# A change to a kernel

A Trainium2 kernel in raw Bass. Each change is traced through the code before it is run; then its result is given, and at the end why.

## The inputs

From the reference program:

~~~python
kernel_name = 'mk_gnn_ffn_d4_gnn_r16_923d71'
~~~

The reference program's inputs, by name, type and shape:

~~~text
x: float32 [625, 512]
src: int32 [10000]
dst: int32 [10000]
edge_attr_128: float32 [10000, 128]
node_vec1: float32 [625, 1]
L0_gnn_eps: float32 []
L0_gnn_W1: float32 [512, 1024]
L0_gnn_b1: float32 [1024]
L0_gnn_g1: float32 [1024]
L0_gnn_be1: float32 [1024]
L0_gnn_W2: float32 [1024, 512]
L0_gnn_b2: float32 [512]
L0_gnn_g2: float32 [512]
L0_gnn_be2: float32 [512]
L0_ffn_router_w: float32 [512, 8]
L0_ffn_w1: float32 [8, 512, 128]
L0_ffn_b1: float32 [8, 128]
L0_ffn_w2: float32 [8, 128, 512]
L0_ffn_b2: float32 [8, 512]
L0_ffn_gamma: float32 [8, 512]
L0_ffn_beta: float32 [8, 512]
L1_gnn_We: float32 [3, 128, 512]
L1_gnn_be: float32 [3, 512]
L1_gnn_eps: float32 [3]
L1_gnn_W1: float32 [3, 512, 512]
L1_gnn_b1: float32 [3, 512]
L1_gnn_W2: float32 [3, 512, 512]
L1_gnn_b2: float32 [3, 512]
L1_gnn_gamma: float32 [3, 512]
L1_gnn_beta: float32 [3, 512]
L1_gnn_Wf: float32 [512, 512]
L1_gnn_bf: float32 [512]
L1_ffn_w_gating: float32 [512, 6]
L1_ffn_gamma: float32 [512]
L1_ffn_w1: float32 [6, 512, 128]
L1_ffn_w2: float32 [6, 128, 512]
L2_gnn_f_w1: float32 [64, 16]
L2_gnn_f_b1: float32 [16]
L2_gnn_f_w2: float32 [16, 16]
L2_gnn_f_b2: float32 [16]
L2_gnn_s1_w: float32 [4, 16, 512]
L2_gnn_s1_b: float32 [4, 512]
L2_gnn_b1_w: float32 [4, 16, 512]
L2_gnn_b1_b: float32 [4, 512]
L2_gnn_wq: float32 [4, 512, 512]
L2_gnn_bq: float32 [4, 512]
L2_gnn_wk: float32 [4, 512, 512]
L2_gnn_bk: float32 [4, 512]
L2_gnn_wv: float32 [4, 512, 512]
L2_gnn_bv: float32 [4, 512]
L2_gnn_wo: float32 [4, 512, 512]
L2_gnn_bo: float32 [4, 512]
L2_gnn_s2_w: float32 [4, 16, 512]
L2_gnn_s2_b: float32 [4, 512]
L2_gnn_b2_w: float32 [4, 16, 512]
L2_gnn_b2_b: float32 [4, 512]
L2_gnn_m_w1: float32 [4, 512, 512]
L2_gnn_m_b1: float32 [4, 512]
L2_gnn_m_w2: float32 [4, 512, 512]
L2_gnn_m_b2: float32 [4, 512]
L2_ffn_router_w: float32 [64, 512]
L2_ffn_bias_corr: float32 [64]
L2_ffn_Wg: float32 [64, 512, 160]
L2_ffn_Wu: float32 [64, 512, 160]
L2_ffn_Wd: float32 [64, 160, 512]
L2_ffn_sWg: float32 [512, 512]
L2_ffn_sWu: float32 [512, 512]
L2_ffn_sWd: float32 [512, 512]
L3_gnn_W1: float32 [512, 512]
L3_gnn_b1: float32 [512]
L3_gnn_W2: float32 [512, 512]
L3_gnn_b2: float32 [512]
L3_ffn_gate_w: float32 [512, 8]
L3_ffn_gate_b: float32 [8]
L3_ffn_w1: float32 [8, 512, 1024]
L3_ffn_b1: float32 [8, 1024]
L3_ffn_w2: float32 [8, 1024, 512]
L3_ffn_b2: float32 [8, 512]
~~~

## The kernel

This version passes the check below. Parts that the changes do not touch are left out, as marked.

~~~python
import concourse.bass as bass
from concourse import mybir
from contextlib import ExitStack
F32 = mybir.dt.float32
BF16 = mybir.dt.bfloat16
I32 = mybir.dt.int32
U32 = mybir.dt.uint32
ALU = mybir.AluOpType
ACT = mybir.ActivationFunctionType
AX = mybir.AxisListType
N, E, D = 625, 10000, 512
R = 125
T = N // R
EC = E // R
HF = 313
NP = 2 * HF
KD = D // 128
NSLOT = 84
# ... lines 19 to 24 left out
    def mark(self, ins):
        ins.then_inc(self.sem, 1)
        self.n += 1
    def wait(self):
        self.engine.wait_ge(self.sem, self.n)
    def link(self, ins):
        self.mark(ins)
        self.wait()
class Ring:
    def __init__(self, readers, sems, slots):
        self.readers, self.sems, self.slots = readers, sems, slots
    def slot(self, j):
        return j % self.slots
# ... lines 38 to 45 left out
def halves(columns):
    return columns.rearrange("p (a n) -> p a n", a=2)
def matmul_rows(nc, out, lhs, rhs, nk):
    for k in range(nk):
        last = nc.tensor.matmul(out, lhs(k), rhs(k), start=(k == 0), stop=(k == nk - 1))
    return last
# ... lines 52 to 65 left out
def layer_norm_dve(nc, dve, b, chain, s, src, dst, eps_col=0, pre=None):
# ... lines 67 to 75 left out
    for t in range(T):
        nc.vector.tensor_scalar(dst[:, t, :], src[:, t, :], b.mv[0:R, t, 0:1], b.rstd[0:R, t:t + 1],
                                ALU.subtract, ALU.mult).then_inc(s["xn_ready"], 1)
def layer_norm_act(nc, act, b, s, eps):
    act.wait_ge(s["stats_ready"], 1)
    nc.scalar.activation(b.std[0:R, 0:T], b.var[0:R, 0:T], ACT.Sqrt, bias=eps).then_inc(s["std_ready"], 1)
def transposes_pe(nc, pe, b, s, src, ready, banks=(6, 7), identity=None):
    for t in range(T):
        if ready is not None:
            pe.wait_ge(ready, t + 1)
        if t >= 2:
            pe.wait_ge(s["xt_ready"], t - 1)
        for k in range(KD):
            last = nc.tensor.transpose(b.ps[:, banks[t % 2], k * R:(k + 1) * R],
                                       src[:, t, k * 128:(k + 1) * 128], b.ident[0:R, 0:R])
        last.then_inc(s["transposed"], 1)
def transposes_act(nc, act, b, s, dst, banks=(6, 7)):
    for t in range(T):
        act.wait_ge(s["transposed"], t + 1)
        nc.scalar.activation(dst[:, :, t * R:(t + 1) * R],
                             b.ps[:, banks[t % 2], 0:KD * R].rearrange("p (k n) -> p k n", k=KD),
                             ACT.Copy).then_inc(s["xt_ready"], 1)
# ... lines 98 to 125 left out
def gather_attributes(nc, pool, p, b, A, slots):
    for t in slots:
        if t >= GATHER_RING:
            pool.wait_ge(p.attr_in[t % GATHER_RING], 16 * (t // GATHER_RING))
        nc.gpsimd.indirect_dma_start(raw_slot(b, t), None, A["edge_attr_128"],
                                     bass.IndirectOffsetOnAxis(ap=b.slot_edge[:, t:t + 1], axis=0))\
            .then_inc(p.attr_in[t % GATHER_RING], 16)
def edges_block(nc, p, b, A):
# ... lines 134 to 138 left out
    p.g0_weights, p.f0_rows, p.f0_w1, p.f0_w2, p.f0_gamma = p.sems("g0_weights", "f0_rows", "f0_w1_in", "f0_w2_in",
                                                                  "f0_gamma_in")
    G, NG, NB = 10, EC // 10, T
    KR, RG, RR, LG = 6, 4, 3, 4
    groups = NSLOT // RG
    qt = b.QT[:, :, :].rearrange("p k n -> p (k n)")
    hf = b.H[:, :, :].rearrange("p t d -> p (t d)")
    def chunk(g):
        at = 8192 + 3968 * (g % 2)
        return (b.W[0:R, at:at + 128 * G].rearrange("p (j n) -> p j n", j=G),
                b.W[0:R, at + 128 * G:at + (128 + NSLOT) * G].rearrange("p (j n) -> p j n", j=G),
                b.W[0:R, at + 2128:at + 2128 + 2 * NSLOT * G].rearrange("p (j f n) -> p j f n", j=G, f=2))
    key_hot = [hf[:, 320 * u:320 * (u + 1)].bitcast(BF16) for u in range(KR)]
    zeros = hf[0:1, 1920:2176].bitcast(BF16)
# ... lines 153 to 162 stand in the diff
            sp.dma_start(b.idx_int[0:R, 0, :], A["src"]).then_inc(s["idx_in"], 16)
            sp.dma_start(b.idx_int[0:R, 1, :], A["dst"]).then_inc(s["idx_in"], 16)
            sp.dma_start(b.X[0:R, :, :], A["x"].rearrange("p (t d) -> p t d", t=T)).then_inc(s["x_in"], 16)
            sp.dma_start(b.cols[:, :], A["cols"]).then_inc(s["cols_in"], 16)
# ... lines 167 to 170 left out
            sp.dma_start(b.router[:, 0:32], A["L0_ffn_router_w"]).then_inc(p.f0_rows, 16)
            sp.dma_start(b.RB[0:8, 0:512], A["L0_ffn_beta"]).then_inc(p.f0_rows, 16)
            for i in range(3):
                sp.dma_start(b.RB[32 * i:32 * i + 8, 512:1024], A["L0_ffn_b2"]).then_inc(p.f0_rows, 16)
            sp.wait_ge(s["cols_in"], 32)
        @block.gpsimd
        def _(pool):
# ... lines 178 to 184 left out
            nc.gpsimd.memset(b.eps5[:, :], 1e-5).then_inc(s["pool_done"], 1)
            nc.gpsimd.memset(b.ident[:, :], 0.0).then_inc(s["ones_set"], 1)
            pool.wait_ge(s["ones_set"], 2)
            nc.gpsimd.affine_select(out=b.ident[:, :], in_=b.ident[:, :], compare_op=ALU.not_equal, fill=1.0,
                                    base=0, pattern=[[-1, 128]], channel_multiplier=1).then_inc(s["pool_done"], 1)
            nc.gpsimd.memset(b.RB[0:96, 512:1024], 0.0).then_inc(s["row_zero"], 1)
            nc.gpsimd.memset(zeros, 0.0).then_inc(s["zeros_ready"], 1)
            nc.gpsimd.memset(b.XT[:, :, :], 0.0).then_inc(s["pool_done"], 1)
            nc.gpsimd.memset(b.CNT[:, :, N:NP], 0.0).then_inc(s["pool_done"], 1)
# ... lines 194 to 200 stand in the diff
            pe.wait_ge(s["tiles_hot"], 1)
            pe.wait_ge(s["constants"], 2)
            hot = b.tile_hot[0:R, :, :].rearrange("p k j -> p (k j)")
            nc.tensor.matmul(b.ps[0:R, 0, 0:NB * EC], b.tri[0:R, 0:R], hot, start=True, stop=True)
            nc.tensor.matmul(b.ps[0:R, 1, 0:NB * EC], b.ones[0:R, 0:R], hot, start=True, stop=True)\
                .then_inc(s["summed"], 1)
            for g in range(NG):
                place_hot, _, fields = chunk(g)
                pe.wait_ge(s["hot_ready"], g + 1)
                for j in range(G):
                    last = nc.tensor.matmul(b.ps[:, 2, 0:2 * NSLOT], place_hot[:, j, :],
                                            fields[:, j, :, :].rearrange("p f n -> p (f n)"),
                                            start=(g == 0 and j == 0), stop=(g == NG - 1 and j == G - 1))
# ... lines 214 to 236 stand in the diff
        @block.vector
        def _(dve):
            c = Chain(dve, s["chain"])
# ... lines 240 to 305 left out
            for g in range(NG):
# ... lines 307 to 313 left out
                c.link(v.tensor_tensor(place_hot, b.iota[0:R, 0:128].unsqueeze(1).to_broadcast([R, G, 128]),
                                       q_of[:, j0:j1].unsqueeze(2).to_broadcast([R, G, 128]), ALU.is_equal))
                c.mark(v.tensor_tensor(fields[:, :, 0, :], slot_hot, key[:, j0:j1].unsqueeze(2).to_broadcast(wide),
                                       ALU.mult))
                v.tensor_tensor(fields[:, :, 1, :], slot_hot, b.eid[0:R, j0:j1].unsqueeze(2).to_broadcast(wide),
                                ALU.mult).then_inc(s["hot_ready"], 1)
            c.link(v.memset(b.slot_tile[0:R, :], 0.0))
            for k in range(NB):
                c.link(v.scalar_tensor_tensor(b.slot_tile[0:R, :], b.iota[0:R, 0:NSLOT], b.few[0:R, 3, k:k + 1],
# ... lines 323 to 333 stand in the diff
                c.mark(v.bn_stats(b.stats[0:R, t, :], b.X[0:R, t, :]))
            c.wait()
            for t in range(T):
# ... lines 337 to 340 left out
            f0, f1, f2 = (b.slot_float[:, i, :] for i in range(3))
            dve.wait_ge(s["sorted_mm"], NG)
            c.mark(v.tensor_copy(i0, b.ps[:, 2, 0:NSLOT]))
            v.tensor_copy(b.slot_edge[:, :], b.ps[:, 2, NSLOT:2 * NSLOT]).then_inc(s["edge_ready"], 1)
# ... lines 345 to 360 left out
            for t in range(NSLOT):
                if t >= KR:
                    dve.wait_ge(s["count_mm"], t - KR + 1)
                v.tensor_scalar(key_hot[t % KR], b.iota[:, :], b.slot_key[:, t:t + 1], None, ALU.is_equal)\
                    .then_inc(s["key_hot"], 1)
# ... lines 366 to 368 left out
                if 2 <= t < 2 + T:
                    k = t - 2
                    v.tensor_scalar(b.XN[0:R, k, :], b.X[0:R, k, :], b.mv[0:R, k, 0:1], b.rstd[0:R, k:k + 1],
# ... lines 372 to 379 stand in the diff
            act.wait_ge(s["stats_ready"], 1)
            nc.scalar.activation(b.std[0:R, 0:T], b.var[0:R, 0:T], ACT.Sqrt, bias=b.eps5[0:R, :])\
                .then_inc(s["std_ready"], 1)
            def distances(g):
                if g >= 2:
                    act.wait_ge(s["row_hot"], g - 1)
                for a in range(RG):
                    nc.scalar.activation(near[g % 2][:, a, :], b.iota[:, 0:R], ACT.Abs,
                                         bias=b.slot_near[:, RG * g + a:RG * g + a + 1]).then_inc(s["near"], 1)
            act.wait_ge(s["unpacked"], 1)
            distances(0)
            for g in range(groups):
                if g + 1 < groups:
                    distances(g + 1)
                act.wait_ge(s["near"], RG * (g + 1))
                if g >= RR:
                    act.wait_ge(s["count_mm"], RG * (g - RR + 1))
                nc.scalar.activation(row_hot[g % RR], near[g % 2], ACT.Relu, scale=-1.0, bias=1.0)\
# ... lines 398 to 407 stand in the diff
    groups = [list(range(G * g, G * (g + 1))) for g in range(NSLOT // G)]
    with nc.Block(no_gpsimd_drain=True) as block:
        def wait_stored(engine, g):
            engine.wait_ge(s["stored_dve" if g % 2 else "stored_act"], g // 2 + 1)
        @block.tensor
        def _(pe):
            for u in range(GATHER_RING):
                pe.wait_ge(p.attr_in[u], 16 * len(range(u, NSLOT, GATHER_RING)))
# ... lines 416 to 433 left out
def l0_gnn_block(nc, p, b, A):
# ... lines 435 to 437 left out
    H1, H2 = 2 * D // 128, D // 128
    W1 = b.W[:, 0:4096].rearrange("p (k n) -> p k n", k=KD)
    W2 = b.W[:, 4096:8192].rearrange("p (k n) -> p k n", k=H1)
    C = b.col_of
    with nc.Block(no_gpsimd_drain=True) as block:
        @block.sync
        def _(sp):
            gamma = b.KT[:, :, :].rearrange("p k n -> p (k n)")[:, 0:2048]
            sp.dma_start(gamma, A["L0_ffn_gamma"][2048:4096].partition_broadcast(128)).then_inc(p.f0_gamma, 16)
            sp.wait_ge(s["mm"], H2 + H1)
            sp.dma_start(b.W[:, 0:4096], A["L0_ffn_w1"]).then_inc(p.f0_w1, 16)
            sp.wait_ge(s["mm"], H2 + H1 + H2)
# ... lines 450 to 459 stand in the diff
            v = nc.vector
            c.mark(v.tensor_scalar(b.eps_col[0:R, :], b.eps_col[0:R, :], 1.0, None, ALU.add))
            for t in range(T):
                c.link(v.tensor_copy(b.P[0:R, t, :], b.CNT[0:R, t, :]))
                v.scalar_tensor_tensor(b.P[0:R, t, t * R:(t + 1) * R], b.ident[0:R, 0:R], b.eps_col[0:R, 0:1],
                                       b.CNT[0:R, t, t * R:(t + 1) * R], ALU.mult, ALU.add).then_inc(s["cnt_ready"], 1)
            def batch_norm(buf, nm, g, be, done_jobs, n):
                for m in range(nm):
                    dve.wait_ge(s["act"], done_jobs + m + 1)
                    c.mark(v.bn_stats(b.bn_st[:, m, 0, :], buf[:, m, 0:HF]))
                    c.link(v.bn_stats(b.bn_st[:, m, 1, :], buf[:, m, HF:N]))
                    c.link(v.bn_aggr(b.bn_mv[:, m, :], b.bn_st[:, m, :, :].rearrange("p a c -> p (a c)")))
                v.tensor_copy(b.bn_var[:, 0:nm], b.bn_mv[:, 0:nm, 1]).then_inc(s["bn_var"], 1)
                dve.wait_ge(s["bn_std"], n)
                c.link(v.reciprocal(b.bn_scale[:, 0:nm], b.bn_std[:, 0:nm]))
                c.link(v.tensor_tensor(b.bn_scale[:, 0:nm], b.bn_scale[:, 0:nm], b.cols[:, g:g + nm], ALU.mult))
# ... lines 476 to 481 stand in the diff
                dve.wait_ge(s["out_t"], t + 1)
                dve.wait_ge(s["sum_ready"], t + 1)
                v.tensor_tensor(b.X[0:R, t, :], b.H[0:R, t, :], b.ps[0:R, t % 4, :], ALU.add).then_inc(s["dve"], 1)
        @block.tensor
        def _(pe):
            for m in range(H2):
# ... lines 488 to 494 left out
                last.then_inc(s["mm"], 1)
            pe.wait_ge(p.g0_weights, 32)
            for m in range(H1):
                ring.acquire(pe, H2 + m)
                if m == 0:
                    ring.wait_read(pe, H2 - 1)
                matmul_columns(nc, b.slot(ring.slot(H2 + m)), 128, lambda k: W1[:, k, m * 128:(m + 1) * 128],
                               lambda k: b.XT[:, k, :], KD).then_inc(s["mm"], 1)
            for m in range(H2):
# ... lines 504 to 511 left out
                last.then_inc(s["mm"], 1)
            for t in range(T):
                if t >= 4:
                    pe.wait_ge(s["dve"], t - 3)
                for k in range(KD):
                    if t == 0:
                        pe.wait_ge(s["bn_done"], H1 + k + 1)
# ... lines 519 to 522 left out
        def _(act):
            for m in range(H2):
                act.wait_ge(s["mm"], m + 1)
                nc.scalar.activation(halves(b.XT[:, m, :]), b.slot(ring.slot(m))[:, :, 0:HF], ACT.Copy)\
                    .then_inc(s["act"], 1)
            for m in range(H1 + H2):
                j = H2 + m
                act.wait_ge(s["mm"], j + 1)
                buf, mm, col = (b.HT, m, C["b1"] + m) if m < H1 else (b.QT, m - H1, C["b2"] + m - H1)
                if m == H1:
                    act.wait_ge(s["mm"], j + 1)
                nc.scalar.activation(halves(buf[:, mm, :]), b.slot(ring.slot(j))[:, :, 0:HF], ACT.Identity,
                                     bias=b.cols[:, col:col + 1]).then_inc(s["act"], 1)
                if m == H1 - 1 or m == H1 + H2 - 1:
# ... lines 537 to 542 left out
                    for q in range(nm):
                        nc.scalar.activation(buf[:, q, :], buf[:, q, :], ACT.Relu, scale=b.bn_scale[:, q:q + 1],
                                             bias=b.bn_bias[:, q:q + 1]).then_inc(s["bn_done"], 1)
def experts_top2(nc, dve, act_unused, c, b, logits, out, s, count):
# ... lines 547 to 567 left out
    c.link(v.reduce_sum(b.few[0:R, 1, 0:T], b.gate_tmp[0:R, :, 0:8], AX.X))
    c.link(v.reciprocal(b.few[0:R, 2, 0:T], b.few[0:R, 1, 0:T]))
    v.tensor_tensor(out, b.gate_tmp[0:R, :, 0:8], b.few[0:R, 2, 0:T].unsqueeze(2).to_broadcast([R, T, 8]),
                    ALU.mult).then_inc(s["gates_ready"], 1)
def experts_top2_act(nc, act, b, s):
    act.wait_ge(s["logits_shifted"], 1)
    nc.scalar.activation(b.gate_tmp[0:R, :, 0:8], b.gate_tmp[0:R, :, 0:8], ACT.Exp).then_inc(s["gates_exp"], 1)
# ... lines 575 to 625 stand in the diff
                    if e:
                        if t == 0:
                            dve.wait_ge(s["affine"], e)
                    dve.wait_ge(s["y_read"], j + 1)
# ... lines 630 to 634 left out
                v.tensor_copy(b.var[0:R, 0:T], b.mv2[0:R, e % 2, :, 1]).then_inc(s["var_ready"], 1)
            def affine(e):
                dve.wait_ge(s["std_e"], e + 1)
                sc, bi = b.aff[0:R, e % 2, 0, :], b.aff[0:R, e % 2, 1, :]
                if e >= 2:
                    dve.wait_ge(s["normed"], T * (e - 1))
                c.link(v.reciprocal(sc, b.std[0:R, 0:T]))
                c.link(v.tensor_tensor(sc, sc, b.gates[0:R, :, e], ALU.mult))
# ... lines 643 to 654 stand in the diff
            for e in range(NE):
# ... lines 656 to 701 stand in the diff
                    j = e * T + t
# ... lines 703 to 727 stand in the diff
                    act.wait_ge(s["affine"], e)
# ... lines 729 to 742 stand in the diff
        @block.vector
        def _(dve):
            layer_norm_dve(nc, dve, b, Chain(dve, s0["chain"]), s0, b.X[0:R, :, :], b.H[0:R, :, :])
        @block.scalar
        def _(act):
            layer_norm_act(nc, act, b, s0, b.eps5[0:R, :])
# ... lines 749 to 752 left out
    sm = semaphores(p, "g1m", "chain", "agg_act", "agg_dve", "transposed", "xt_ready", "mm", "act", "dve", "relu",
# ... lines 754 to 767 left out
    with nc.Fori(0, 3) as layer:
        with nc.Block() as block:
            @block.sync
            def _(sp):
# ... lines 772 to 779 left out
                for t in range(T):
                    sp.wait_ge(se["hb_ready"], t + 1)
                    sp.dma_start(hb[t * R:(t + 1) * R, :], b.V[0:R, t, :]).then_inc(se["hb_stored"], 16)
# ... lines 783 to 788 left out
            def _(pool):
                pool.wait_ge(se["hb_stored"], 16 * T)
                for t in range(NSLOT):
                    if t >= GR:
                        pool.wait_ge(se["sum_mm"], t - GR + 1)
                    nc.gpsimd.indirect_dma_start(
                        edges[t % GR], None, hb,
                        bass.IndirectOffsetOnAxis(ap=b.slot_src[:, t:t + 1], axis=0)).then_inc(arrived[t % GR], 16)
            @block.tensor
            def _(pe):
# ... lines 799 to 807 left out
                for k in range(T):
                    nc.tensor.matmul(sums[:, k * D:(k + 1) * D], eps_eye, b.H[0:R, k, :], start=True, stop=False,
                                     skip_group_check=True)
                for t in range(NSLOT):
                    off = pe.value_load(b.slot_off[0:1, t:t + 1], min_val=0, max_val=(T - 1) * D)
# ... lines 813 to 816 left out
                    nc.tensor.matmul(sums[:, bass.ds(off, D)], hot[t % HR], edges[t % GR], start=False, stop=False,
                                     skip_group_check=True).then_inc(se["sum_mm"], 1)
                for k in range(T):
                    nc.tensor.matmul(sums[:, k * D:(k + 1) * D], zeros[:, 0:R], zeros[:, 0:D], start=False, stop=True,
                                     skip_group_check=True)
# ... lines 822 to 849 left out
        with nc.Block(no_gpsimd_drain=True) as block:
# ... lines 851 to 875 left out
            def _(act):
# ... lines 877 to 880 left out
                for m in range(KD):
                    act.wait_ge(s["mm"], m + 1)
                    nc.scalar.activation(halves(b.HT[:, m, :]), b.slot(ring.slot(m))[:, :, 0:HF], ACT.Relu,
                                         bias=b.lcols[:, m:m + 1]).then_inc(s["act"], 1)
# ... lines 885 to 936 left out
    NE = 6
# ... lines 938 to 1015 left out
                v.tensor_tensor(b.H[0:R, t, :], b.H[0:R, t, :], b.RB[0:R, 0:512], ALU.mult).then_inc(s["scaled"], 1)
# ... lines 1017 to 1051 left out
def l2_start_block(nc, p, b, A):
# ... lines 1053 to 1057 left out
    C = b.col_of
# ... lines 1059 to 1061 left out
    with nc.Block(no_gpsimd_drain=True) as block:
# ... lines 1063 to 1104 left out
        def _(act):
# ... lines 1106 to 1113 left out
            nc.scalar.activation(halves(hid), b.slot(0)[0:16, :, 0:HF], ACT.Silu,
                                 bias=b.cols[0:16, C["f_b1"]:C["f_b1"] + 1]).then_inc(s["h1"], 1)
            act.wait_ge(s["cond_mm"], 1)
            act.wait_ge(s["ones"], 1)
            nc.scalar.activation(halves(b.GT[0:16, :]), b.slot(1)[0:16, :, 0:HF], ACT.Identity,
                                 bias=b.cols[0:16, C["f_b2"]:C["f_b2"] + 1]).then_inc(s["cond"], 1)
# ... lines 1120 to 1138 left out
def l2_gnn_blocks(nc, p, b, A):
# ... lines 1140 to 1152 left out
    with nc.Fori(0, 4) as layer:
# ... lines 1154 to 1157 left out
        with nc.Block(no_gpsimd_drain=True) as block:
# ... lines 1159 to 1202 left out
            def _(act):
# ... lines 1204 to 1206 left out
                for m in range(NH):
                    j = NH + m
                    act.wait_ge(s["mm"], j + 1)
                    nc.scalar.activation(halves(b.KT[:, m, :]), b.slot(ring.slot(j))[:, :, 0:HF], ACT.Identity,
                                         bias=b.lcols[:, 4 + m:5 + m]).then_inc(s["act"], 1)
# ... lines 1212 to 1285 left out
                    v.tensor_tensor(b.H[0:R, t, :], b.H[0:R, t, :], b.XN[0:R, t, :], ALU.add).then_inc(s["added"], 1)
# ... lines 1287 to 1312 left out
        with nc.Block(no_gpsimd_drain=True) as block:
# ... lines 1314 to 1328 left out
                    v.tensor_tensor(b.H[0:R, t, :], b.H[0:R, t, :], b.V[0:R, t, :], ALU.add).then_inc(s["added"], 1)
# ... lines 1330 to 1343 left out
            def _(act):
                layer_norm_act(nc, act, b, s, b.eps5[0:R, :])
                transposes_act(nc, act, b, s, b.XT)
                for m in range(KD):
                    act.wait_ge(s["mm"], m + 1)
                    nc.scalar.activation(halves(b.HT[:, m, :]), b.slot(ring2.slot(m))[:, :, 0:HF], ACT.Relu,
                                         bias=b.lcols[:, 8 + m:9 + m]).then_inc(s["act"], 1)
# ... lines 1351 to 1358 left out
    NE, NG, TG, K = 64, 8, 4, 6
# ... lines 1360 to 1463 left out
                v.tensor_tensor(b.X[0:R, t, :], b.X[0:R, t, :], b.ps[0:R, t, :], ALU.add).then_inc(s["added"], 1)
# ... lines 1465 to 1467 left out
def route_block(nc, p, b, tag, r, hot, gates):
    NE, K, NS = r.ne, r.k, r.ns
# ... lines 1470 to 1482 left out
    before = scratch(0, (T + 1) * NE).rearrange("p (t e) -> p t e", t=T + 1)
    places = scratch(384, T * NE).rearrange("p (t e) -> p t e", t=T)
    pick = scratch(704, T * NE).rearrange("p (t e) -> p t e", t=T)
# ... lines 1486 to 1578 left out
def route_pool(nc, pool, b, s, r, U, arrived, scattered, transposed, scaled):
    NS = r.ns
# ... lines 1581 to 1637 left out
def l2_routed_blocks(nc, p, b, A, r):
    HE, HC = 160, 80
    NS, WR, GR, YR = r.ns, 7, 8, 4
# ... lines 1641 to 1824 left out
def l3_ffn_block(nc, p, b, A):
    NE = 8
    s = semaphores(p, "f3", "chain", "loaded", "stats_ready", "std_ready", "xn_ready", "transposed", "xt_ready", "logits",
             "logits_shifted", "gates_exp", "gates_ready", "gates_t", "gt_ready", "b2_mm", "b2_added")
    with nc.Block(no_gpsimd_drain=True) as block:
# ... lines 1830 to 1853 left out
        def _(act):
# ... lines 1855 to 1858 left out
            gt = b.GT[0:8, 0:4 * R].rearrange("p (t n) -> p t n", t=4)
# ... lines 1860 to 1875 left out
def l3_routed_blocks(nc, p, b, A, r):
    NS, U, H2 = r.ns, 2, 2 * D // 128
# ... lines 1878 to 1885 left out
    bias = [b.lcols[:, 0:8], b.lcols[:, 8:16]]
# ... lines 1887 to 1889 left out
    with nc.Block() as block:
# ... lines 1891 to 1945 left out
        def _(act):
            def step(sl, i, u):
                act.wait_ge(w1_in[u], 32 * (i + 1))
                for m in range(H2):
                    act.wait_ge(s["hidden_mm"], sl * H2 + m + 1)
                    if m == 0:
                        wait_positive(act, s["y_mm"], sl - 1)
                    nc.scalar.activation(hT[u][:, m, :], b.ps[:, 1 + m % 4, 0:128], ACT.Relu,
                                         bias=bias[u][:, m:m + 1]).then_inc(s["hidden_ready"], 1)
            steps(act, step)
        @block.vector
        def _(dve):
            v = nc.vector
            def rows_out(sl, u):
                dve.wait_ge(s["x_mm"], sl + 1)
                if not (isinstance(sl, int) and sl < 2):
                    dve.wait_ge(s["hidden_mm"], (sl - 1) * H2)
                v.tensor_scalar(xT[u % 2], b.ps[:, 0, :].rearrange("p (k n) -> p k n", k=KD), 1.0, None, ALU.mult)\
                    .then_inc(s["xt_ready"], 1)
            def step(sl, i, u):
                if inside(sl + 1):
                    rows_out(sl + 1, u + 1)
                dve.wait_ge(s["y_mm"], sl + 1)
                wait_positive(dve, scattered[u], 16 * i)
                v.tensor_scalar(b.result[u][:, :], b.ps[:, 6 + u, :], b.slot_weight[:, bass.ds(sl, 1)], None,
                                ALU.mult).then_inc(s["scaled"], 1)
            rows_out(0, 0)
            steps(dve, step)
def output_block(nc, p, b, out):
    stored, = p.sems("out_stored")
    with nc.Block() as block:
        @block.sync
        def _(sp):
            sp.dma_start(out.rearrange("p (t d) -> p t d", t=T), b.X[0:R, :, :]).then_inc(stored, 16)
# ... lines 1980 to 1982 left out
def build(nc, A, out, hb, route2, route3):
    ctx = ExitStack()
    with ctx:
# ... lines 1986 to 1988 left out
        b.ps = ctx.enter_context(nc.psum_tensor("ps", [128, 8, 512], F32))
        b.slot = lambda j: b.ps[:, 2 * j:2 * j + 2, :]
        b.X = sb("X", [128, T, D])
        b.XN = sb("XN", [128, T, D])
        b.H = sb("H", [128, T, D])
        b.V = sb("V", [128, T, D])
        b.XT = sb("XT", [128, KD, NP])
        b.HT = sb("HT", [128, 8, NP])
        b.QT = sb("QT", [128, KD, NP])
        b.KT = sb("KT", [128, KD, NP])
        b.CNT = sb("CNT", [128, T, NP])
# ... lines 2000 to 2002 left out
        b.RB = sb("RB", [128, 2048])
        b.ident, b.tri = sb("ident", [128, 128]), sb("tri", [128, 128])
# ... lines 2005 to 2009 left out
        b.cols = sb("cols", [128, sum(n for _, n in _COLS)])
        b.col_of, at = {}, 0
# ... lines 2012 to 2015 left out
        b.eps5, b.eps6, b.half_pi = sb("eps5", [128, 1]), sb("eps6", [128, 1]), sb("half_pi", [128, 1])
# ... lines 2017 to 2023 left out
        b.router = b.RB[:, 1536:1792]
        b.logits, b.gates = sb("logits", [128, T, 8]), sb("gates", [128, T, 8])
        b.gate_tmp, b.gate_hot = sb("gate_tmp", [128, T, 8]), sb("gate_hot", [128, T, 8])
        b.top_val, b.top_idx, b.top_idxf = (sb("top_val", [128, T, 8]), sb("top_idx", [128, T, 8], U32),
# ... lines 2028 to 2033 stand in the diff
        b.smax, b.nmax, b.den = sb("smax", [128, 20]), sb("nmax", [128, 20]), sb("den", [128, 20])
        b.scatter_idx = [sb(f"scatter_idx{u}", [128, 1], I32) for u in range(SLOT_UNROLL)]
        b.gather_idx = [sb(f"gather_idx{u}", [128, 1], I32) for u in range(SLOT_UNROLL)]
        qt, kt = (x[:, :, :].rearrange("p k n -> p (k n)") for x in (b.QT, b.KT))
# ... lines 2038 to 2043 left out
        b.slot_src, b.slot_edge, b.slot_off = (lf[:, 512 + 128 * i:512 + 128 * i + NSLOT].bitcast(I32) for i in range(3))
# ... lines 2045 to 2053 left out
        b.affine = [ht[0:17, 0:2 * D], ht[0:17, 3200:3200 + 2 * D]]
        at = [0]
        def take(n):
            at[0] += n
            return ht[:, at[0] - n:at[0]]
        b.tile_ge, b.tile_hot = (take(T * EC).rearrange("p (k j) -> p k j", k=T) for _ in range(2))
        b.scan_a, b.scan_b = (take(T * (EC + 64)).rearrange("p (k j) -> p k j", k=T) for _ in range(2))
        b.slot_tmp = take(6 * EC).rearrange("p (a j) -> p a j", a=6)
        b.place = take(3 * EC).bitcast(I32).rearrange("p (a j) -> p a j", a=3)
# ... lines 2063 to 2069 stand in the diff
        release_semaphores(nc, p)
        attributes_block(nc, p, b, A)
        l1_gnn_blocks(nc, p, b, A, hb)
        release_semaphores(nc, p)
# ... lines 2074 to 2090 left out
def _layout(inputs):
# ... lines 2092 to 2104 left out
    cols = [col(a["L0_gnn_b1"]), col(a["L0_gnn_g1"]), col(a["L0_gnn_be1"]), col(a["L0_gnn_b2"]), col(a["L0_gnn_g2"]),
# ... lines 2106 to 2155 left out
    A = {k[3:]: nc.dram_tensor(k, v.shape, mybir.dt.from_np(v.dtype), kind="ExternalInput").ap()
         for k, v in arrays.items()}
# ... lines 2158 to 2169 left out
~~~

## The check

Each version is built for the chip and then run in the instruction-level simulator with its race detector on. The run must end, and the outputs must be finite and agree with the reference within bounds. A version can fail by a data race, a semaphore race, a deadlock, NaN or inf, wrong values, a read of memory that it has not written, or a refusal by the build. The simulator fills memory that was never written with NaN and refuses most reads of bytes that still belong to an earlier tile.

## Change 1, to the kernel above

~~~diff
--- before.py
+++ after.py
@@ -153,10 +153,12 @@
     near = [qt[:, 512 * u:512 * u + RG * R].rearrange("p (a n) -> p a n", a=RG) for u in range(2)]
     row_hot = [qt[:, 1024 + 256 * u:1280 + 256 * u].bitcast(BF16)[:, 0:RG * R].rearrange("p (a n) -> p a n", a=RG)
                for u in range(RR)]
-    counts = b.ps[0:R, :, :].rearrange("p a n -> p (a n)")[:, 0:3328]
+    counts = b.ps[0:R, :, :].rearrange("p a n -> p (a n)")
+    near_tiles, far_tiles = counts[:, 0:1280], counts[:, 1536:4096]
     def counts_of(k):
-        at = 640 * k + (128 if k >= 3 else 0)
-        return counts[:, at:at + 640].rearrange("p (a n) -> p a n", a=T)[:, :, 0:R]
+        of = near_tiles.rearrange("p (d a n) -> p d a n", d=T, a=2)[:, :, k, 0:R] if k < 2 else \
+            far_tiles.rearrange("p (d a n) -> p d a n", d=T, a=4)[:, :, k - 2, 0:R]
+        return b.CNT[0:R, k, 0:N].rearrange("p (d n) -> p d n", d=T), of
     with nc.Block(no_gpsimd_drain=True) as block:
         @block.sync
         def _(sp):
@@ -194,7 +196,9 @@
             nc.gpsimd.memset(b.eps6[:, :], 1e-6).then_inc(s["pool_done"], 1)
             nc.gpsimd.memset(b.half_pi[:, :], TWO_PI / 4).then_inc(s["pool_done"], 1)
             pool.wait_ge(s["edge_ready"], 1)
-            gather_attributes(nc, pool, p, b, A, range(0, EARLY))
+            for t in range(EARLY):
+                pool.wait_ge(s["count_mm"], 3 * t + 1)
+                gather_attributes(nc, pool, p, b, A, (t,))
             pool.wait_ge(s["pool_done"], 6)
         @block.tensor
         def _(pe):
@@ -214,23 +218,24 @@
                 last.then_inc(s["sorted_mm"], 1)
             pe.wait_ge(s["zeros_ready"], 1)
             pe.wait_ge(s["unpacked"], 1)
-            for a in range(7):
+            for a in range(8):
                 nc.tensor.matmul(b.ps[0:R, a, :], zeros[:, 0:R], zeros[:, 0:512], start=True, stop=False,
                                  skip_group_check=True)
             pe.wait_ge(s["offsets"], 1)
             bases = [[pe.alloc_register(f"count_base{i}_{u}") for u in range(LG)] for i in range(2)]
             for t in range(NSLOT):
                 if t % LG == 0:
-                    pe.load(bases[t // LG % 2], b.slot_count[0:1, t:t + LG])
-                off = pe.snap(bases[t // LG % 2][t % LG], min_val=0, max_val=(T - 1) * 640 + 128)
+                    pe.load(bases[t // LG % 2], b.slot_off[0:1, t:t + LG])
+                off = pe.snap(bases[t // LG % 2][t % LG], min_val=0, max_val=(T - 1) * D)
+                half = pe.snap(off >> 1, min_val=0, max_val=(T - 1) * D // 2)
                 pe.wait_ge(s["key_hot"], t + 1)
                 pe.wait_ge(s["row_hot"], t // RG + 1)
-                for k in range(T):
-                    last = nc.tensor.matmul(counts[:, 128 * k:][:, bass.ds(off, R)], row_hot[t // RG % RR][:, t % RG, :],
-                                            key_hot[t % KR][:, 128 * k:128 * k + R], start=False, stop=False,
-                                            skip_group_check=True)
-                last.then_inc(s["count_mm"], 1)
-            for a in range(7):
+                row = row_hot[t // RG % RR][:, t % RG, :]
+                nc.tensor.matmul(near_tiles[:, bass.ds(half, 256)], row, key_hot[t % KR][:, 0:256], start=False,
+                                 stop=False, skip_group_check=True)
+                nc.tensor.matmul(far_tiles[:, bass.ds(off, 384)], row, key_hot[t % KR][:, 256:640], start=False,
+                                 stop=False, skip_group_check=True).then_inc(s["count_mm"], 1)
+            for a in range(8):
                 last = nc.tensor.matmul(b.ps[0:R, a, :], zeros[:, 0:R], zeros[:, 0:512], start=False, stop=True,
                                         skip_group_check=True)
             last.then_inc(s["counted"], 1)
@@ -323,11 +328,7 @@
                                               b.slot_tile[0:R, :], ALU.is_ge, ALU.add))
             c.link(v.tensor_scalar(b.slot_tile[0:R, :], b.slot_tile[0:R, :], float(NB - 1), float(D),
                                    ALU.min, ALU.mult))
-            c.mark(v.tensor_copy(b.slot_off[0:R, :], b.slot_tile[0:R, :]))
-            third = b.slot_float[0:R, 0, :]
-            c.link(v.tensor_scalar(third, b.slot_tile[0:R, :], 3.0 * D, 128.0, ALU.is_ge, ALU.mult))
-            v.scalar_tensor_tensor(b.slot_count[0:R, :], b.slot_tile[0:R, :], 640.0 / D, third, ALU.mult, ALU.add)\
-                .then_inc(s["offsets"], 1)
+            v.tensor_copy(b.slot_off[0:R, :], b.slot_tile[0:R, :]).then_inc(s["offsets"], 1)
             for t in range(T):
                 if t == 0:
                     dve.wait_ge(s["x_in"], 16)
@@ -372,8 +373,8 @@
                                     ALU.subtract, ALU.mult).then_inc(s["xn_ready"], 1)
             dve.wait_ge(s["pool_done"], 6)
             dve.wait_ge(s["counted"], 1)
-            for k in (3, 4):
-                v.tensor_copy(b.CNT[0:R, :, k * R:(k + 1) * R], counts_of(k)).then_inc(s["cnt_dve"], 1)
+            for k in (2, 3, 4):
+                v.tensor_copy(*counts_of(k)).then_inc(s["cnt_dve"], 1)
         @block.scalar
         def _(act):
             act.wait_ge(s["pool_done"], 1)
@@ -398,10 +399,9 @@
                     .then_inc(s["row_hot"], 1)
             act.wait_ge(s["pool_done"], 6)
             act.wait_ge(s["counted"], 1)
-            for k in (0, 1, 2):
-                nc.scalar.activation(b.CNT[0:R, :, k * R:(k + 1) * R], counts_of(k), ACT.Copy)\
-                    .then_inc(s["cnt_act"], 1)
-EARLY = 40
+            for k in (0, 1):
+                nc.scalar.activation(*counts_of(k), ACT.Copy).then_inc(s["cnt_act"], 1)
+EARLY, LATE = 28, 16
 def attributes_block(nc, p, b, A):
     s = semaphores(p, "attr", "transposed", "stored_act", "stored_dve")
     G = 4
@@ -450,10 +450,16 @@
             sp.dma_start(b.W[:, 4096:8192], A["L0_ffn_w2"]).then_inc(p.f0_w2, 16)
         @block.gpsimd
         def _(pool):
-            for t in range(T):
-                nc.gpsimd.tensor_tensor(b.H[0:R, t, :], b.X[0:R, t, :], b.XN[0:R, t, :], ALU.add)\
-                    .then_inc(s["sum_ready"], 1)
-            gather_attributes(nc, pool, p, b, A, range(EARLY, NSLOT))
+            slot = EARLY
+            for m in range(H2 + H1 + H2):
+                pool.wait_ge(s["mm"], m + 1)
+                if m == H2:
+                    for t in range(T):
+                        nc.gpsimd.tensor_tensor(b.H[0:R, t, :], b.X[0:R, t, :], b.XN[0:R, t, :], ALU.add)\
+                            .then_inc(s["sum_ready"], 1)
+                n = 2 if m < H2 + H1 else 4
+                gather_attributes(nc, pool, p, b, A, range(slot, slot + n))
+                slot += n
         @block.vector
         def _(dve):
             c = Chain(dve, s["chain"])
@@ -476,6 +482,18 @@
                 c.link(v.tensor_tensor(b.bn_bias[:, 0:nm], b.bn_scale[:, 0:nm], b.bn_mv[:, 0:nm, 0], ALU.mult))
                 v.tensor_tensor(b.bn_bias[:, 0:nm], b.cols[:, be:be + nm], b.bn_bias[:, 0:nm], ALU.subtract)\
                     .then_inc(s["bn_affine"], 1)
+            b2 = b.RB[0:96, 512:1024]
+            rest, rounded = b.V[0:96, 0, :], b.V[0:96, 1, 0:256].bitcast(BF16)
+            dve.wait_ge(p.f0_rows, 80)
+            c.mark(v.tensor_tensor(b.pick_f32[0:96, :], b.ident[0:96, 0:8], b.ident[0:96, 32:40], ALU.add))
+            c.link(v.tensor_copy(rounded, b2))
+            c.link(v.tensor_tensor(rest, b2, rounded, ALU.subtract))
+            c.mark(v.tensor_tensor(b.pick[0:96, :], b.pick_f32[0:96, :], b.ident[0:96, 64:72], ALU.add))
+            c.mark(v.tensor_copy(b.pieces[0:32, :], rounded[0:32, :]))
+            c.mark(v.tensor_copy(b.pieces[32:64, :], rest[32:64, :]))
+            c.link(v.tensor_copy(rounded[64:96, :], rest[64:96, :]))
+            c.link(v.tensor_tensor(rest[64:96, :], rest[64:96, :], rounded[64:96, :], ALU.subtract))
+            c.mark(v.tensor_copy(b.pieces[64:96, :], rest[64:96, :]))
             batch_norm(b.HT, H1, C["g1"], C["be1"], H2, 1)
             batch_norm(b.QT, H2, C["g2"], C["be2"], H2 + H1, 2)
             for t in range(T):
@@ -575,51 +593,44 @@
 def l0_ffn_block(nc, p, b, A):
     s = semaphores(p, "f0", "chain", "stats_ready", "std_ready", "xn_ready", "transposed", "xt_ready",
              "logits", "logits_copied", "logits_shifted", "gates_exp", "gates_ready", "gates_t", "gt_ready", "beta_mm", "beta_added",
-             "hidden_mm", "hidden_ready", "y_mm", "y_read", "var_ready", "std_e", "affine", "normed", "scaled", "added")
-    NE = 8
+             "hidden_mm", "hidden_ready", "y_mm", "y_read", "var_ready", "std_e", "affine", "normed", "scaled", "added",
+             "added_pool")
+    NE, TD = 8, 3
+    TP = T - TD
     W1 = b.W[:, 0:4096].rearrange("p (e k f) -> p e k f", e=NE, k=KD)
     W2 = b.W[:, 4096:8192].rearrange("p (e n) -> p e n", e=NE)
     half = [x[:, :, :].rearrange("p k n -> p (k n)")[:, 0:2048] for x in (b.QT, b.KT)]
     gamma = [h[:, 512 * e:512 * (e + 1)] for h in half for e in range(4)]
-    b2 = b.RB[0:96, 512:1024]
-    pieces = b.QT[:, :, :].rearrange("p k n -> p (k n)")[0:96, 2048:2304].bitcast(BF16)
-    rest, rounded = b.HT[0:96, 7, 0:512], b.HT[0:96, 6, 0:256].bitcast(BF16)
     S = [b.H[0:R, :, :], b.V[0:R, :, :], b.P[0:R, :, 0:D]]
     C = b.col_of["f0b1"]
     with nc.Block(no_gpsimd_drain=True) as block:
         @block.sync
         def _(sp):
             sp.dma_start(half[0], A["L0_ffn_gamma"][0:2048].partition_broadcast(128)).then_inc(p.f0_gamma, 16)
+            sp.wait_ge(s["added"], TD * NE)
+            sp.wait_ge(s["added_pool"], TP * NE)
         @block.vector
         def _(dve):
             c = Chain(dve, s["chain"])
             v = nc.vector
             layer_norm_dve(nc, dve, b, c, s, b.X[0:R, :, :], b.XN[0:R, :, :])
-            dve.wait_ge(p.f0_rows, 80)
-            c.mark(v.tensor_tensor(b.pick_f32[0:96, :], b.ident[0:96, 0:8], b.ident[0:96, 32:40], ALU.add))
-            c.link(v.tensor_copy(rounded, b2))
-            c.link(v.tensor_tensor(rest, b2, rounded, ALU.subtract))
-            c.mark(v.tensor_tensor(b.pick[0:96, :], b.pick_f32[0:96, :], b.ident[0:96, 64:72], ALU.add))
-            c.mark(v.tensor_copy(pieces[0:32, :], rounded[0:32, :]))
-            c.mark(v.tensor_copy(pieces[32:64, :], rest[32:64, :]))
-            c.link(v.tensor_copy(rounded[64:96, :], rest[64:96, :]))
-            c.link(v.tensor_tensor(rest[64:96, :], rest[64:96, :], rounded[64:96, :], ALU.subtract))
-            c.link(v.tensor_copy(pieces[64:96, :], rest[64:96, :]))
             dve.wait_ge(s["logits"], 1)
             v.tensor_copy(b.logits[0:R, :, 0:8], b.ps[0:R, 5, 0:40].rearrange("p (t e) -> p t e", t=T))\
                 .then_inc(s["logits_copied"], 1)
             dve.wait_ge(s["logits_copied"], 1)
             experts_top2(nc, dve, None, c, b, b.logits[0:R, :, 0:8], b.gates[0:R, :, 0:8], s, 0)
-            for t in range(T):
-                dve.wait_ge(s["beta_mm"], t + 1)
-                v.tensor_tensor(b.X[0:R, t, :], b.X[0:R, t, :], b.ps[0:R, 4 + t % 2, :], ALU.add)\
-                    .then_inc(s["beta_added"], 1)
+            dve.wait_ge(s["gates_ready"], 1)
+            def wait_added(e, t):
+                if t < TD:
+                    dve.wait_ge(s["added"], TD * e + t + 1)
+                else:
+                    dve.wait_ge(s["added_pool"], TP * e + t - TD + 1)
             def statistics(e):
                 sb = S[e % 3]
                 for t in range(T):
                     j = e * T + t
                     if e >= 3:
-                        dve.wait_ge(s["added"], T * (e - 3) + t + 1)
+                        wait_added(e - 3, t)
                     dve.wait_ge(s["y_mm"], j + 1)
                     v.tensor_tensor(sb[:, t, :], b.XN[0:R, t, :], b.ps[0:R, 4 + j % 4, :], ALU.add)\
                         .then_inc(s["y_read"], 1)
@@ -643,12 +654,12 @@
                 v.scalar_tensor_tensor(bi, b.mv2[0:R, e % 2, :, 0], -1.0, sc, ALU.mult, ALU.mult)\
                     .then_inc(s["affine"], 1)
             def accumulate(e):
-                for t in range(T):
+                for t in range(TD):
                     dve.wait_ge(s["scaled"], e * T + t + 1)
-                    if e or t >= 0:
-                        dve.wait_ge(s["beta_added"], T)
                     if e:
-                        dve.wait_ge(s["added"], T * (e - 1) + t + 1)
+                        dve.wait_ge(s["added"], TD * (e - 1) + t + 1)
+                    if e == NE - 1:
+                        dve.wait_ge(s["beta_added"], t + 1)
                     v.tensor_tensor(b.X[0:R, t, :], b.X[0:R, t, :], S[e % 3][:, t, :], ALU.add)\
                         .then_inc(s["added"], 1)
             statistics(0)
@@ -656,46 +667,51 @@
                 affine(e)
                 if e + 1 < NE:
                     statistics(e + 1)
+                else:
+                    for t in range(T):
+                        dve.wait_ge(s["beta_mm"], t + 1)
+                        wait_added(e - 1, t)
+                        v.tensor_tensor(b.X[0:R, t, :], b.X[0:R, t, :], b.ps[0:R, 2 + t % 2, :], ALU.add)\
+                            .then_inc(s["beta_added"], 1)
                 accumulate(e)
         @block.gpsimd
         def _(pool):
             pool.wait_ge(p.f0_gamma, 32)
+            slot = NSLOT - LATE
             for e in range(NE):
                 for t in range(T):
                     pool.wait_ge(s["normed"], e * T + t + 1)
                     nc.gpsimd.tensor_tensor(S[e % 3][:, t, :], S[e % 3][:, t, :], gamma[e][0:R, :], ALU.mult)\
                         .then_inc(s["scaled"], 1)
+                for t in range(TD, T):
+                    pool.wait_ge(s["scaled"], e * T + t + 1)
+                    if e:
+                        pool.wait_ge(s["added_pool"], TP * (e - 1) + t - TD + 1)
+                    if e == NE - 1:
+                        pool.wait_ge(s["beta_added"], t + 1)
+                    nc.gpsimd.tensor_tensor(b.X[0:R, t, :], b.X[0:R, t, :], S[e % 3][:, t, :], ALU.add)\
+                        .then_inc(s["added_pool"], 1)
+                gather_attributes(nc, pool, p, b, A, range(slot, slot + LATE // NE))
+                slot += LATE // NE
         @block.tensor
         def _(pe):
-            transposes_pe(nc, pe, b, s, b.XN[0:R, :, :], s["xn_ready"])
-            pe.wait_ge(s["xt_ready"], T)
-            pe.wait_ge(p.f0_rows, 80)
-            for t in range(T):
-                last = matmul_rows(nc, b.ps[0:R, 5, t * 8:(t + 1) * 8], lambda k: b.XT[:, k, t * R:(t + 1) * R],
-                                   lambda k: b.router[:, k * 8:(k + 1) * 8], KD)
-            last.then_inc(s["logits"], 1)
             def hidden(e):
                 if e >= 2:
                     pe.wait_ge(s["hidden_ready"], e - 1)
                 matmul_columns(nc, b.slot(e % 2), 128, lambda k: W1[:, e, k, :], lambda k: b.XT[:, k, :], KD)\
                     .then_inc(s["hidden_mm"], 1)
+            transposes_pe(nc, pe, b, s, b.XN[0:R, :, :], s["xn_ready"])
+            pe.wait_ge(s["xt_ready"], T)
             pe.wait_ge(p.f0_w1, 16)
             hidden(0)
+            pe.wait_ge(p.f0_rows, 80)
+            for t in range(T):
+                last = matmul_rows(nc, b.ps[0:R, 5, t * 8:(t + 1) * 8], lambda k: b.XT[:, k, t * R:(t + 1) * R],
+                                   lambda k: b.router[:, k * 8:(k + 1) * 8], KD)
+            last.then_inc(s["logits"], 1)
             hidden(1)
-            pe.wait_ge(s["gates_ready"], 1)
-            for t in range(T):
-                last = nc.tensor.transpose(b.ps[0:8, 6 + t // 4, (t % 4) * 128:(t % 4) * 128 + R],
-                                           b.gates[0:R, t, 0:8], b.ident[0:R, 0:R])
-            last.then_inc(s["gates_t"], 1)
-            pe.wait_ge(s["gt_ready"], 2)
+            pe.wait_ge(p.f0_w2, 16)
             pe.wait_ge(s["logits_copied"], 1)
-            for t in range(T):
-                if t >= 2:
-                    pe.wait_ge(s["beta_added"], t - 1)
-                nc.tensor.matmul(b.ps[0:R, 4 + t % 2, :], b.GT[0:8, t * R:(t + 1) * R], b.RB[0:8, 0:512],
-                                 start=True, stop=True).then_inc(s["beta_mm"], 1)
-            pe.wait_ge(s["beta_added"], T)
-            pe.wait_ge(p.f0_w2, 16)
             for e in range(NE):
                 pe.wait_ge(s["hidden_ready"], e + 1)
                 for t in range(T):
@@ -703,25 +719,34 @@
                     if j >= 4:
                         pe.wait_ge(s["y_read"], j - 3)
                     bank = b.ps[0:R, 4 + j % 4, :]
-                    nc.tensor.matmul(bank, b.pick[0:96, e:e + 1].to_broadcast([96, R]), pieces, start=True, stop=False)
+                    nc.tensor.matmul(bank, b.pick[0:96, e:e + 1].to_broadcast([96, R]), b.pieces, start=True, stop=False)
                     nc.tensor.matmul(bank, b.HT[:, e, t * R:(t + 1) * R], W2[:, e, :], start=False, stop=True)\
                         .then_inc(s["y_mm"], 1)
                 if e + 2 < NE:
                     hidden(e + 2)
+                if e == NE - 2:
+                    pe.wait_ge(s["gates_ready"], 1)
+                    for t in range(T):
+                        last = nc.tensor.transpose(b.ps[0:8, t // 4, (t % 4) * 128:(t % 4) * 128 + R],
+                                                   b.gates[0:R, t, 0:8], b.ident[0:R, 0:R])
+                    last.then_inc(s["gates_t"], 1)
+            pe.wait_ge(s["gt_ready"], 2)
+            for t in range(T):
+                if t >= 2:
+                    pe.wait_ge(s["beta_added"], t - 1)
+                nc.tensor.matmul(b.ps[0:R, 2 + t % 2, :], b.GT[0:8, t * R:(t + 1) * R], b.RB[0:8, 0:512],
+                                 start=True, stop=True).then_inc(s["beta_mm"], 1)
         @block.scalar
         def _(act):
-            layer_norm_act(nc, act, b, s, b.eps5[0:R, :])
-            transposes_act(nc, act, b, s, b.XT)
-            for e in range(2):
+            def hidden_out(e):
                 act.wait_ge(s["hidden_mm"], e + 1)
                 nc.scalar.activation(halves(b.HT[:, e, :]), b.slot(e % 2)[:, :, 0:HF], ACT.Relu,
                                      bias=b.cols[:, C + e:C + e + 1]).then_inc(s["hidden_ready"], 1)
+            layer_norm_act(nc, act, b, s, b.eps5[0:R, :])
+            transposes_act(nc, act, b, s, b.XT)
+            hidden_out(0)
             experts_top2_act(nc, act, b, s)
-            act.wait_ge(s["gates_t"], 1)
-            gt = b.GT[0:8, 0:4 * R].rearrange("p (t n) -> p t n", t=4)
-            nc.scalar.activation(gt, b.ps[0:8, 6, :].rearrange("p (t n) -> p t n", t=4)[:, :, 0:R], ACT.Copy)\
-                .then_inc(s["gt_ready"], 1)
-            nc.scalar.activation(b.GT[0:8, 4 * R:N], b.ps[0:8, 7, 0:R], ACT.Copy).then_inc(s["gt_ready"], 1)
+            hidden_out(1)
             for e in range(NE):
                 act.wait_ge(s["var_ready"], e + 1)
                 if e:
@@ -729,14 +754,18 @@
                 nc.scalar.activation(b.std[0:R, 0:T], b.var[0:R, 0:T], ACT.Sqrt, bias=b.eps6[0:R, :])\
                     .then_inc(s["std_e"], 1)
                 if e + 2 < NE:
-                    act.wait_ge(s["hidden_mm"], e + 3)
-                    nc.scalar.activation(halves(b.HT[:, e + 2, :]), b.slot(e % 2)[:, :, 0:HF], ACT.Relu,
-                                         bias=b.cols[:, C + e + 2:C + e + 3]).then_inc(s["hidden_ready"], 1)
+                    hidden_out(e + 2)
                 act.wait_ge(s["affine"], e + 1)
                 for t in range(T):
                     nc.scalar.activation(S[e % 3][:, t, :], S[e % 3][:, t, :], ACT.Identity,
                                          scale=b.aff[0:R, e % 2, 0, t:t + 1], bias=b.aff[0:R, e % 2, 1, t:t + 1])\
                         .then_inc(s["normed"], 1)
+                if e == NE - 2:
+                    act.wait_ge(s["gates_t"], 1)
+                    gt = b.GT[0:8, 0:4 * R].rearrange("p (t n) -> p t n", t=4)
+                    nc.scalar.activation(gt, b.ps[0:8, 0, :].rearrange("p (t n) -> p t n", t=4)[:, :, 0:R], ACT.Copy)\
+                        .then_inc(s["gt_ready"], 1)
+                    nc.scalar.activation(b.GT[0:8, 4 * R:N], b.ps[0:8, 1, 0:R], ACT.Copy).then_inc(s["gt_ready"], 1)
 def l1_gnn_blocks(nc, p, b, A, hb):
     s0 = semaphores(p, "g1s", "chain", "stats_ready", "std_ready", "xn_ready")
     with nc.Block(no_gpsimd_drain=True) as block:
@@ -2028,6 +2057,7 @@
                                             sb("top_idxf", [128, T, 8]))
         b.combine = b.RB[:, 512:832].rearrange("p (t e) -> p t e", t=T)
         b.GT = sb("GT", [128, NP])
+        b.pieces = b.RB[0:96, 1792:2048].bitcast(BF16)
         b.pick_f32, b.pick = sb("pick_f32", [128, 8]), sb("pick", [128, 8], BF16)
         b.few, b.few_int = sb("few", [128, 5, T]), sb("few_int", [128, 2, T], I32)
         b.row_has = sb("row_has", [128, T])
@@ -2063,7 +2093,7 @@
         b.slot_tile = take(NSLOT)
         b.slot_int = take(4 * NSLOT).bitcast(I32).rearrange("p (a j) -> p a j", a=4)
         b.slot_float = take(3 * NSLOT).rearrange("p (a j) -> p a j", a=3)
-        b.slot_near, b.slot_key, b.slot_count = take(NSLOT), take(NSLOT), take(NSLOT).bitcast(I32)
+        b.slot_near, b.slot_key = take(NSLOT), take(NSLOT)
         edges_block(nc, p, b, A)
         l0_gnn_block(nc, p, b, A)
         l0_ffn_block(nc, p, b, A)
~~~

### Trace

1. Hunks in order.
- `counts` becomes all of PSUM, split into `near_tiles` (columns 0:1280) and `far_tiles` (1536:4096); `counts_of(k)` returns a CNT/PSUM pair.
- Pool: `EARLY` gathers are paced by `count_mm`.
- PE: eight zeroing matmuls, `slot_off` for `slot_count`, two matmuls per slot instead of five.
- DVE: `slot_count` arithmetic removed; `slot_off` carries `offsets`.
- Evacuation: DVE takes k=2,3,4, ACT takes 0,1. `EARLY, LATE = 28, 16`.
- l0_gnn: Pool paces gathers by `mm` and delays the H sums; DVE builds `b.pick` and `b.pieces` here, using V as scratch.
- l0_ffn: `added_pool`, X additions split by t, beta moved to the end, gate transposes to banks 0,1, beta matmuls to banks 2,3, late gathers, SP waits.
- Allocation: `b.pieces` in RB 1792:2048; `slot_count` dropped.

2. Does the new count layout give the same CNT? Formerly tile k, key block a went to `CNT[0:R, a, kR:(k+1)R]`. Now the near matmul at `half` = 256d writes keys 0:256, so block a sits at 256d+128a. `counts_of(k)` reads `(d a n)` with a=2 at index k into `CNT[0:R, k, 0:N]` as `(d n)`, which is CNT[row, k, dR+n]. The far matmul at 512d writes keys 256:640, blocks 2,3,4 at 0,128,256, read with a=4 at index k-2. Both views are [125,5,125]. It is the same mapping.

3. Does a dynamic write leave a bank or the tensor? Near offsets are 0,256,512,768,1024 with width 256: each inside one 512-column bank, the last ending at 1280. Far starts in bank 3, offsets 0..2048, width 384: bank 3+d, ending at 2432 of 2560. `key_hot` holds 320 fp32 words, that is 640 bf16 columns, so 256:640 exists. `off >> 1` with bound 1024 matches. How the expression is lowered cannot be seen; raw register values are taken through `snap`, so a later reload of `bases` does not stale them.

4. Accumulation bits: the Trainium skill's PSUM page says a first matmul clears bits over a whole bank on the quadrants it touches and that any matmul write sets bits on its columns. The eight `start=True` zero matmuls cover columns 0:512 of banks 0..7 for 125 partitions, so all four quadrants. Later writes with `start=False` add onto zero. Bank 2 still held sorted results; the PE waits `unpacked` first, as it did when a ran to 6. The gap (1280:1536) is never read.

5. Evacuation collision: ACT reads columns 0:1280, banks 0,1,2; DVE reads 1536 on, banks 3..7. No bank is shared, and both wait `counted`, raised by the last closing matmul. The increments change to `cnt_dve` 3 and `cnt_act` 2; every engine's printed tail in this block shows no wait on either.

6. `offsets`: `v.tensor_copy(b.slot_off..., b.slot_tile...)` follows a `c.link` on slot_tile and itself carries the increment; `pe.load` comes after `pe.wait_ge(s["offsets"], 1)`. slot_off is int32 tile*512, max 2048, the same value l1's `value_load` uses. slot_float 0 loses one writer and is rewritten as f0 anyway.

7. Rings: `count_mm` is now on the far matmul only. The near matmul is earlier on the PE, and the TensorE page says matmuls complete in program order, so key_hot (ring 6) and row_hot (ring 3) are still released correctly. Pool waits 3t+1: t=0 gives 1, t=14 gives 43, t=27 gives 82, at most 84. The Pool does not feed the counting after its memsets, so no cycle.

8. Gather total: slots 0..27 in edges; in l0_gnn m=0..11 takes 2 each (24), m=12..15 takes 4 each (16), reaching 68. ffn starts at 84-16=68 and takes 2 for each of 8 experts: 84. `attributes_block` waits the full count per `attr_in` ring member. raw_slot's address is in omitted lines; slots 0..39 were already filled before and read after the ffn, and the later ones too, so the region already had to survive it. slot_edge lies between slot_src and slot_off in `lf`, both of which are needed in l1; what else touches `lf` is not printed.

9. l0_gnn Pool: `mm` reaches 4+8+4=16. H sums run after mm≥5 and before DVE's `sum_ready` waits. Could DVE block mm? Its batch norms wait on other engines only through `act` and `bn_std`; the sum waits come after both. No cycle.

10. Pieces: `f0_rows` 80 equals router, beta and three b2 DMAs at 16. `rounded` is linked before `rest`; `pick_f32` is marked before that link, hence complete before `pick`. `rounded[64:96]` is linked before the subtraction, which is linked before `pieces[64:96]`. Three 32-partition copies fill 0:96; 256 words give 512 bf16 columns. The first reader is the PE in the next block. RB 1792:2048 is clear of beta, b2 and router. Any other users of V in this block would lie in omitted lines; in the printed ones V first serves as S[1] later.

11. ffn PE banks: transposes in 6,7 end with `xt_ready` T. hidden(0) uses 0,1; logits bank 5; hidden(1) 2,3. The y loop waits `logits_copied` before reaching bank 5. Gate transposes into 0,1 come at e=6, after `hidden_ready` 7, so hidden(6) has been read. Beta into 2,3 comes after `hidden_ready` 8, so hidden(7) has been read; t≥2 waits `beta_added` t-1. DVE's statistics meanwhile read 4..7, so they share no bank with these; its beta additions read 2,3, each after `beta_mm`.

12. Is there a cycle at the end? ACT at e=6 sends normed(6), then waits `gates_t`; PE needs y_read to 31 (statistics(6)) and `gates_ready`, neither needing ACT's later work. ACT then writes GT, does e=7. PE y(7) needs hidden_out(7), issued at ACT's e=5. DVE: affine(6), statistics(7), accumulate(6), affine(7), beta, accumulate(7). Beta waits `added_pool` 12+t-2, that is 13,14 for t=3,4, from Pool e=6, which does not wait for beta. Pool e=7 waits `beta_added` 4,5, which DVE raises before accumulate(7). This closes without a loop.

13. X races: columns t<3 are DVE's, t=3,4 Pool's. At e=0 the Pool writes X after `normed`, reached through affine, y_mm and `xn_ready`, so layer norm's X reads are finished. DVE's beta add to t=3 waits `added_pool`≥13, all seven Pool adds; the Pool's eighth waits `beta_added` 4. DVE at t<3 waits `added` 18+t+1 and then `beta_added` t+1.

14. S reuse: statistics(e≥3) calls `wait_added(e-3, t)`: e=3,t=0 waits added 1; e=3,t=4 waits added_pool 2; e=7,t=3 waits added_pool 9, the first of expert 4. The Pool's own add waits `scaled`. With the old beta wait removed, `dve.wait_ge(s["gates_ready"], 1)` orders the gates for affine.

15. The block has `no_gpsimd_drain=True`, so could the Pool's X writes outlive it? SP waits `added` 24 and `added_pool` 16, the exact totals 3*8 and 2*8, before the block ends and before `release_semaphores`. attr_in increments still in flight cross the release as before, and are waited later.

16. Weighing: no fault follows from the printed lines. Remaining doubt is in unseen users of V and RB in l0_gnn, and the lowering of `off >> 1`. The riskiest new access is Pool's X addition beside DVE's; it closes with `wait_added(e - 1, t)` and `pool.wait_ge(s["beta_added"], t + 1)`. The forecast is a pass.

Verdict before the run: it passes the check (chance of passing: 85 in 100).

### Result

The version passed the check. It also gave the right result on a Trainium2 chip.

## Why change 1 passed

A near version failed with a semaphore race:

~~~text
SemaphoreRace: SP (I-4176) clears semaphore 177:f0_added_pool from 16 to 0 but is not ordered after these increments of it, which may then land after it:
  Pool (I-3707) (incremented it to 15)
  Pool (I-3711) (incremented it to 16)
~~~

From that version to this one:

~~~diff
--- before.py
+++ after.py
@@ -608,4 +608,6 @@
         def _(sp):
             sp.dma_start(half[0], A["L0_ffn_gamma"][0:2048].partition_broadcast(128)).then_inc(p.f0_gamma, 16)
+            sp.wait_ge(s["added"], TD * NE)
+            sp.wait_ge(s["added_pool"], TP * NE)
         @block.vector
         def _(dve):
~~~

The change gives two of the five row tiles of `b.X` to the Pool: `for t in range(TD, T)` adds `S[e % 3][:, t, :]` and raises `added_pool`, 2 × 8 = 16 times. Without SP's two waits, every increment inside the block but the last two is waited for: `statistics` waits for experts 0 to 4, the Pool's own `added_pool` wait and DVE's `wait_added(e - 1, t)` for those up to expert 6, which is 14. Increments 15 and 16, of expert 7, then have no reader in the block.

`nc.Block(no_gpsimd_drain=True)` is used here, and SP clears the semaphores afterwards. The near version fails there: SP (I-4176) clears `f0_added_pool` from 16 to 0 and is not ordered after Pool (I-3707) and (I-3711), the increments to 15 and 16, which may land after the clear.

The passing version adds two waits on SP. `sp.wait_ge(s["added_pool"], TP * NE)` asks for 16, the full count, so SP's later clear follows both increments. `sp.wait_ge(s["added"], TD * NE)` asks for DVE's 24.

The deciding rule comes from the message: a clear must be ordered after every earlier increment of its semaphore. The code supplies the counts. The version passed the simulator and, separately, gave the right result on the chip; no chip run of the near version is shown.

The trace in hindsight. The forecast was right. Step 15 decided it: it recounted 3*8 = 24 and 2*8 = 16 and tied SP's two waits to the block's end and the semaphore release, which is the order the near version lacked. Step 16 ranks `b.X` as the riskiest access instead; the run shows the clear of `added_pool` to be a real risk too.

Steps 3, 8, 10 and 16 left doubts on the lowering of `off >> 1`, on `lf`, and on omitted users of V and RB. The pass and the right chip result settle these for this version. Step 5 covers only the printed tail of its block.

To carry over. When work and a new semaphore move to the Pool in a block built with `no_gpsimd_drain=True`, check that the last increments are waited for before the engine that clears the semaphore reaches the clear.
